# A change to a kernel

A Trainium2 kernel in raw Bass. Each change is traced through the code before it is run; then its result is given, and at the end why.

## The inputs

From the reference program:

~~~python
kernel_name = 'mk_adaln_ffn_d2_seqx_r4_a8d453'
~~~

The reference program's inputs, by name, type and shape:

~~~text
x: float32 [16, 256, 256]
cond_1024: float32 [16, 256]
L0_cond_router_W: float32 [512, 8]
L0_cond_router_bias: float32 [8]
L0_cond_w1: float32 [256, 512]
L0_cond_w3: float32 [256, 512]
L0_cond_w2: float32 [512, 256]
L0_cond_W1e: float32 [8, 256, 256]
L0_cond_W2e: float32 [8, 256, 256]
L0_ffn_gamma: float32 [256]
L0_ffn_beta: float32 [256]
L0_ffn_w_q: float32 [2048, 256]
L0_ffn_keys: float32 [8, 64, 2, 128]
L0_ffn_key_in: float32 [4096, 256]
L0_ffn_key_out: float32 [4096, 256]
L1_cond_Wx: float32 [256, 1024]
L1_cond_Wh: float32 [256, 1024]
L1_cond_b: float32 [1024]
L1_ffn_ln1_g: float32 [256]
L1_ffn_ln1_b: float32 [256]
L1_ffn_w_qkv: float32 [256, 768]
L1_ffn_b_qkv: float32 [768]
L1_ffn_w_o: float32 [256, 256]
L1_ffn_b_o: float32 [256]
L1_ffn_ln2_g: float32 [256]
L1_ffn_ln2_b: float32 [256]
L1_ffn_gate_w: float32 [256, 8]
L1_ffn_gate_b: float32 [8]
L1_ffn_W1: float32 [8, 256, 1024]
L1_ffn_b1: float32 [8, 1024]
L1_ffn_W2: float32 [8, 1024, 256]
L1_ffn_b2: float32 [8, 256]
~~~

## The kernel

This version passes the check below. Parts that the changes do not touch are left out, as marked.

~~~python
import concourse.bass as bass
from concourse import mybir
from contextlib import ExitStack
NB, T, D = 16, 256, 256
N = NB * T
class Program:
    def __init__(self, nc, ctx):
        self.nc, self.ctx = nc, ctx
        self.q = {k: [] for k in ("tensor", "vector", "scalar", "gpsimd", "sync")}
        self.sem = {k: ctx.enter_context(nc.semaphore("s_" + k)) for k in self.q}
        self.count = {k: 0 for k in self.q}
        self.seen = {k: {} for k in self.q}
        self.nsem = 0
        self.dma_count = {}
        self.dsems = []
    def wait(self, eng, after):
        for tok in after:
            if tok is None:
                continue
            sem, v = tok
            if self.seen[eng].get(id(sem), 0) < v:
                self.seen[eng][id(sem)] = v
                self.q[eng].append(lambda e, sem=sem, v=v: e.wait_ge(sem, v))
    def op(self, eng, f, *after, sig=True):
        self.wait(eng, after)
        if not sig:
            self.q[eng].append(f)
            return None
        self.count[eng] += 1
        s = self.sem[eng]
        self.q[eng].append(lambda e: f(e).then_inc(s, 1))
        return (s, self.count[eng])
    def new_sem(self, name):
        s = self.ctx.enter_context(self.nc.semaphore(name))
        self.dma_count[id(s)] = 0
        self.dsems.append(s)
        return s
    def dma(self, eng, out, in_, sem, *after):
        self.wait(eng, after)
        self.dma_count[id(sem)] += 16
        self.q[eng].append(lambda e: e.dma_start(out, in_).then_inc(sem, 16))
        return (sem, self.dma_count[id(sem)])
    def emit(self, block):
        for name in self.q:
            def body(e, items=self.q[name]):
                for f in items:
                    f(e)
            start = {"tensor": block.tensor, "vector": block.vector, "scalar": block.scalar,
                            "gpsimd": block.gpsimd, "sync": block.sync}[name]
            start(body)
class Arena:
    def __init__(self, t, words):
        self.t, self.words, self.at = t, words, 0
    def take(self, *dims, dt=None):
        n = 1
        for d in dims:
            n *= d
        half = dt is not None and mybir.dt.size(dt) == 2
        w = (n + 1) // 2 if half else n
        w = (w + 7) // 8 * 8
        v = self.t[:, self.at:self.at + w]
        self.at += w
        assert self.at <= self.words, (self.at, self.words)
        if dt is not None:
            v = v.bitcast(dt)
        v = v[:, 0:n]
        if len(dims) == 2:
            v = v.rearrange("p (a b) -> p a b", a=dims[0])
        elif len(dims) == 3:
            v = v.rearrange("p (a b c) -> p a b c", a=dims[0], b=dims[1])
        elif len(dims) == 4:
            v = v.rearrange("p (a b c d) -> p a b c d", a=dims[0], b=dims[1], c=dims[2])
        return v
def build(nc, I, out, dbg=None):
    f32, f16, u32 = mybir.dt.float32, mybir.dt.float16, mybir.dt.uint32
    ALU, ACT, AX = mybir.AluOpType, mybir.ActivationFunctionType, mybir.AxisListType
    WORDS = 53200
    ctx = ExitStack()
    with ctx:
        P = Program(nc, ctx)
        arena = Arena(ctx.enter_context(nc.sbuf_tensor("arena", [128, WORDS], f32)), WORDS)
        ps = ctx.enter_context(nc.psum_tensor("ps", [128, 4096], f32))
        x1d = nc.dram_tensor("x1_scratch", [T, NB, D], f32, kind="Internal").ap()
        x2d = nc.dram_tensor("x2_scratch", [32, 128, D], f32, kind="Internal").ap()
        xsd = nc.dram_tensor("xs_scratch", [9216, D], f32, kind="Internal").ap()
        ysd = nc.dram_tensor("ys_scratch", [9216, D], f32, kind="Internal").ap()
        op, dma = P.op, P.dma
        take = arena.take
        def take_at(at, *dims, dt=None):
            keep, arena.at = arena.at, at
            v = take(*dims, dt=dt)
            arena.at = keep
            return v
        def bank(b, n=1):
            return ps[:, 512 * b:512 * (b + n)]
        free = [()] * 8
        def mm(o, l, r, start, stop, *after, sig=False):
            return op("tensor", lambda e: e.matmul(o, l, r, start=start, stop=stop), *after, sig=sig)
        def tr(o, i, *after, sig=False):
            return op("tensor", lambda e: e.transpose(o, i, ident), *after, sig=sig)
        def act(o, i, fn, *after, bias=0.0, scale=1.0, acc=None):
            if acc is None:
                return op("scalar", lambda e: e.activation(o, i, fn, bias=bias, scale=scale), *after)
            return op("scalar", lambda e: e.activation(o, i, fn, bias=bias, scale=scale, accum_out=acc), *after)
        def tt(o, a, b, alu, *after):
            return op("vector", lambda e: e.tensor_tensor(o, a, b, alu), *after)
        def ts(o, a, s1, s2, o0, o1, *after):
            if o1 is None:
                return op("vector", lambda e: e.tensor_scalar(o, a, s1, None, o0), *after)
            return op("vector", lambda e: e.tensor_scalar(o, a, s1, s2, o0, o1), *after)
        def stt(o, a, s, b, o0, o1, *after):
            return op("vector", lambda e: e.scalar_tensor_tensor(o, a, s, b, o0, o1), *after)
        def cp(o, i, *after):
            return op("vector", lambda e: e.tensor_copy(o, i), *after)
        def red(o, i, alu, *after, neg=False):
            return op("vector", lambda e: e.tensor_reduce(o, i, AX.X, alu, negate=neg), *after)
        def mx8(o, i, *after):
            return op("vector", lambda e: e.max(o, i), *after)
        def ix8(o, m, v, *after):
            return op("vector", lambda e: e.max_index(o, m, v), *after)
        def recip(o, i, *after):
            return op("vector", lambda e: e.reciprocal(o, i), *after)
        def load(tile, name, *after, eng="sync"):
            s = P.new_sem("l_" + name)
            return dma(eng, tile, I[name], s, *after)
        def barrier():
            toks = [(P.sem[k], P.count[k]) for k in P.q if P.count[k]]
            for k in P.q:
                P.wait(k, toks)
        ident = take(128)
        t_id = load(ident, "ident")
        iota8 = take(8)
        t_i8 = load(iota8, "iota8")
        epst = take(1)
        t_eps = op("vector", lambda e: e.memset(epst, 1e-5))
        base = arena.at
# ... lines 137 to 141 left out
        def finish():
            P.wait("sync", [(v, P.dma_count[id(v)]) for v in P.dsems])
            P.emit(ctx.enter_context(nc.Block()))
        xcT = take(2, N)
# ... lines 146 to 150 left out
        w1, w3, w2 = take(2, 512), take(2, 512), take(4, 256)
        t_xT = {}
        def load_x(s, *after):
            t_xT[s] = dma("sync", xT[s % 2], I["xT"][:, :, 512 * s:512 * (s + 1)], s_xT[s % 2], *after)
# ... lines 155 to 159 left out
        TL = take(8)
# ... lines 161 to 172 left out
        free[0] = (t_TL,)
# ... lines 174 to 265 left out
        for k in P.q:
            P.wait(k, [t_zero])
        barrier()
        arena.at = after_a
# ... lines 270 to 292 left out
        wq, kT, Wh = take(16, 256), take(16, 64), take(2, 1024)
# ... lines 294 to 312 left out
        arena.at = mark
# ... lines 314 to 317 left out
        G = take(32, 128)
        X = take(128, 64, dt=f16)
# ... lines 320 to 328 left out
        Z = take(3, 2, 64)
# ... lines 330 to 342 left out
        free = [()] * 8
        V = {"X_read": None, "G": [None] * 16, "out": [None] * 16, "xW": [None, None], "xW_read": [None, None],
             "xr": {}, "x1s": [None, None], "x1_read": [None, None]}
        NBLK = 32
        def gdense(blk, jp):
            b = 2 + jp % 2
            for i in range(2):
                for k in range(2):
                    t = mm(bank(b)[:, 128 * i:128 * i + 128], kin[:, k, 2 * jp + i, :], xcT[:, k, 128 * blk:128 * blk + 128],
                           k == 0, k == 1, t_kin, *free[b], sig=(i == 1 and k == 1))
            V["G"][jp] = act(G[:, 2 * jp:2 * jp + 2, :], bank(b)[:, 0:256].rearrange("p (a b) -> p a b", a=2), ACT.Gelu,
                             t, V["out"][jp])
            free[b] = (V["G"][jp],)
        def sim_xn(blk):
            n0 = 128 * blk
            for c in range(2):
                V["xn"] = act(xn[:, c, :], xcT[:, c, n0:n0 + 128], ACT.Identity, t_ab, V.get("xn_read"),
                              bias=b_[:, c:c + 1], scale=a_[:, c:c + 1])
        def sim_mm(h):
            for k in range(2):
                t = mm(bank(h), xn[:, k, :], Kc[:, k, 512 * h:512 * h + 512], k == 0, k == 1, V["xn"], t_Kc,
                       *free[h], sig=(k == 1))
            V["xn_read"] = V["sim"] = t
# ... lines 366 to 403 left out
            def dup(v):
                return v.unsqueeze(1).to_broadcast([128, 2, 64])
# ... lines 406 to 425 left out
        def xbuild():
            for i in range(4):
                t3 = tt(X[:, 32 * i:32 * i + 32, :], iot, xh16[:, i].unsqueeze(1).to_broadcast([128, 32, 64]),
                        ALU.is_equal, V["sp"], t_iot, V["X_read"])
                yield 1
            t3 = tt(Y12[:, 1], iot, xl16.unsqueeze(1).to_broadcast([128, 32, 64]), ALU.is_equal, V["sp"])
            yield 1
            for i in range(2):
                t3 = tt(Y12[:, i], Y12[:, 1], wv[:, i].unsqueeze(1).to_broadcast([128, 32, 64]), ALU.mult, t3)
                yield 1
            V["X"] = t3
# ... lines 437 to 449 left out
        def outmm(jp):
            for j in (2 * jp, 2 * jp + 1):
                t = mm(bank(7)[:, 0:256], G[:, j, :], kout[:, j, :], j == 0, j == 31, V["A"], t_kout, *free[7],
                       sig=(j % 2 == 1))
            V["out"][jp] = t
        def x1_add(blk):
            bb = blk % 2
            t_x1 = tt(x1[:, bb], bank(7)[:, 0:256], xr[:, bb], ALU.add, V["out"][15], V["xr"][blk], V["x1s"][bb],
                      V["x1_read"][bb])
            V["x1s"][bb] = dma("sync", x1d[8 * blk:8 * blk + 8].rearrange("t b d -> (t b) d"), x1[:, bb], s_x1[bb], t_x1)
            if blk + 2 < NBLK:
                V["xr"][blk + 2] = dma("sync", xr[:, bb, :], I["xtb"][blk + 2], s_xr[bb], t_x1)
            V["x1"] = t_x1
        def x1_tr(blk):
            bb, n0 = blk % 2, 128 * blk
            for c in range(2):
                t = tr(bank(7)[:, 256 + 128 * c:384 + 128 * c], x1[:, bb, 128 * c:128 * c + 128], V["x1"], sig=(c == 1))
            V["x1_read"][bb] = t
            V["x1T"] = act(xcT[:, :, n0:n0 + 128], bank(7)[:, 256:512].rearrange("p (a b) -> p a b", a=2), ACT.Copy, t)
            free[7] = (V["x1"], V["x1T"])
        def xw(blk, hb):
            n0 = 128 * blk
            for c in range(4):
                for k in range(2):
                    t = mm(bank(7)[:, 128 * c:128 * c + 128], Wx[:, k, 512 * hb + 128 * c:512 * hb + 128 * c + 128],
                           xcT[:, k, n0:n0 + 128], k == 0, k == 1, V["x1T"], *free[7], sig=(k == 1 and c == 3))
            o = xW[:, blk % 2, :, 4 * hb:4 * hb + 4, :]
            t = tt(o, bank(7).rearrange("p (c t b) -> p t c b", c=4, b=16),
                   lb[:, 4 * hb:4 * hb + 4].unsqueeze(1).unsqueeze(3).to_broadcast([128, 8, 4, 16]), ALU.add, t,
                   V["xW_read"][blk % 2])
            free[7] = (t,)
            V["xW"][blk % 2] = t
        L = {"h": None, "c": t_c}
        def split_h(src, n, after):
            t = cp(h3[:, n, :, 0], src, after)
            L["h1"] = t
            t = tt(hr, src, h3[:, n, :, 0], ALU.subtract, t)
            t2 = cp(h3[:, n, :, 1], hr, t)
            L["h3"] = tt(h3[:, n, :, 2], hr, h3[:, n, :, 1], ALU.subtract, t2)
# ... lines 489 to 518 left out
        def drive(gen, steps, total):
            at, every = 0.0, total / max(1, len(steps))
            steps = list(steps)
            for w in gen:
                at += w
                while steps and at >= every:
                    at -= every
                    step(steps.pop(0))
            for s_ in steps:
                step(s_)
        def run(gen):
            for _ in gen:
                pass
# ... lines 532 to 577 left out
        ZAT = 9
# ... lines 579 to 587 left out
        for t_ in range(8 * NBLK - 8, 8 * NBLK):
            step(t_)
        t_x1s = list(V["x1s"])
        barrier()
        if dbg:
            dma("sync", dbg["hT"], xcT, P.new_sem("dbg1"))
        if dbg and dbg.get('upto') == 3:
            return finish()
        arena.at = after_a
        hall = take(32, 256)
        lnp = take(4, 2)
        qkv_at = arena.at
        wqkv, wo = take(2, 768), take(2, 256)
        bqk, msk = take(4), take(8)
        bv, bo = take(256), take(256)
        t_l = [load(lnp, "ln"), load(wqkv, "wqkv"), load(wo, "wo"), load(bqk, "bqk"), load(msk, "mask"), load(bv, "bv"),
               load(bo, "bo")]
        stt6, mv1, rstd = take(32, 6), take(32, 2), take(32)
        free = [()] * 8
        hT = xcT.rearrange("p c (t b) -> p c t b", b=16)
        for m in range(32):
            q, thf = m // 2, m % 2
            b = m % 4
            for c in range(2):
                t = tr(bank(b)[:, 128 * c:128 * c + 128], hT[:, c, 128 * thf:128 * thf + 128, q], *free[b],
                       sig=(c == 1))
            t = act(hall[:, m], bank(b)[:, 0:256], ACT.Copy, t, scale=0.5)
            free[b] = (t,)
            t = op("vector", lambda e, m=m: e.bn_stats(stt6[:, m], hall[:, m]), t)
            t = op("vector", lambda e, m=m: e.bn_aggr(mv1[:, m], stt6[:, m]), t)
        t = act(rstd, mv1[:, :, 1], ACT.Sqrt, t, t_eps, bias=epst)
        t_rstd = recip(rstd, rstd, t)
        barrier()
        arena_m = arena.at
        xh = take(2, 256)
        h1T = take(2, 256)
        qT, kT_ = [take(2, 256) for _ in range(2)], take(2, 256)
        kM = [take(16, 256) for _ in range(2)]
        vv = [take(2, 256) for _ in range(2)]
        NP = 4
        Pp = [take(2, 256) for _ in range(NP)]
        PT = [take(4, 128) for _ in range(NP)]
        nm = [take(2) for _ in range(NP)]
        sm = [take(2, 16) for _ in range(2)]
        rs = take(2, 16)
        on, oT = take(2, 256), take(2, 256)
        free = [()] * 8
        R = {k: None for k in ("xh", "h1T", "kT", "on", "oT")}
        Q = {"q": [None, None], "k": [None, None], "v": [None, None], "S": [None, None], "PV": [None, None],
             "rs": [None, None]}
        def pre(sq):
            i = sq % 2
            for j in range(2):
                m = 2 * sq + j
                t = ts(xh[:, j], hall[:, m], mv1[:, m, 0:1], rstd[:, m:m + 1], ALU.subtract, ALU.mult, t_rstd, R["xh"])
            yield
            for c in range(2):
                for j in range(2):
                    t1 = tr(bank(0)[:, 256 * c + 128 * j:256 * c + 128 * j + 128], xh[:, j, 128 * c:128 * c + 128], t,
                            *free[0], sig=(j == 1))
            R["xh"] = t1
            for c in range(2):
                t_n = act(h1T[:, c], bank(0)[:, 256 * c:256 * c + 256], ACT.Identity, t1, *t_l, R["h1T"],
                          bias=lnp[:, 1, c:c + 1], scale=lnp[:, 0, c:c + 1])
            free[0] = (t_n,)
            yield
            for c in (2, 3, 0, 1):
                for k in range(2):
                    t = mm(bank(0)[:, 0:256], wqkv[:, k, 128 * c:128 * c + 128], h1T[:, k], k == 0, k == 1, t_n,
                           *free[0], sig=(k == 1))
                if c < 2:
                    t = ts(qT[i][:, c], bank(0)[:, 0:256], bqk[:, c:c + 1], 0.25, ALU.add, ALU.mult, t, Q["S"][i])
                else:
                    t = act(kT_[:, c - 2], bank(0)[:, 0:256], ACT.Identity, t, R["kT"], bias=bqk[:, c:c + 1])
                    t_k = t
                free[0] = (t,)
                yield
            Q["q"][i] = t
            for h in range(16):
                t = op("gpsimd", lambda e, h=h: e.tensor_scalar(kM[i][:, h], kT_[:, h // 8], msk[:, h % 8:h % 8 + 1], None,
                                                                ALU.mult), t_k, Q["S"][i])
            Q["k"][i] = R["kT"] = t
            for j in range(2):
                for k in range(2):
                    t = mm(bank(0)[:, 0:256], h1T[:, k, 128 * j:128 * j + 128], wqkv[:, k, 512:768], k == 0, k == 1,
                           *free[0], sig=(k == 1))
                R["h1T"] = t
                t = tt(vv[i][:, j], bank(0)[:, 0:256], bv, ALU.add, t, Q["PV"][i])
                free[0] = (t,)
                yield
            Q["v"][i] = t
        def post(sq):
            i = sq % 2
            t = recip(rs, sm[i], Q["rs"][i])
            for qb in range(2):
                t_on = tt(on[:, qb].rearrange("p (a b) -> p a b", a=16),
                          bank(6 + i)[:, 256 * qb:256 * qb + 256].rearrange("p (a b) -> p a b", a=16),
                          rs[:, qb].unsqueeze(2).to_broadcast([128, 16, 16]), ALU.mult, t, Q["PV"][i], R["on"])
            free[6 + i] = (t_on,)
            yield
            yield
            for c in range(2):
                for j in range(2):
                    t1 = tr(bank(1)[:, 256 * c + 128 * j:256 * c + 128 * j + 128], on[:, j, 128 * c:128 * c + 128], t_on,
                            *free[1], sig=(j == 1))
            R["on"] = t1
            t_oT = act(oT, bank(1).rearrange("p (a b) -> p a b", a=2), ACT.Copy, t1, R["oT"])
            free[1] = (t_oT,)
            yield
            for j in range(2):
                for k in range(2):
                    t = mm(bank(1)[:, 256 * j:256 * j + 256], oT[:, k, 128 * j:128 * j + 128], wo[:, k], k == 0, k == 1,
                           t_oT, *free[1], sig=(k == 1))
            R["oT"] = t
            yield
            for j in range(2):
                m = 2 * sq + j
                t1 = tt(hall[:, m], bank(1)[:, 256 * j:256 * j + 256], hall[:, m], ALU.add, t)
                free[1] = (t1,)
                t1 = tt(hall[:, m], hall[:, m], bo, ALU.add, t1)
                t1 = op("vector", lambda e, m=m: e.bn_stats(stt6[:, m], hall[:, m]), t1)
                op("vector", lambda e, m=m: e.bn_aggr(mv1[:, m], stt6[:, m]), t1)
                yield
        t_e, t_pt, t_tr, t_pv = {}, {}, {}, {}
        def scores(n):
            sq, qb, p_ = n // 16, n // 8 % 2, n % 8
            i, c, b = sq % 2, p_ // 4, 2 + n % 2
            t = mm(bank(b), qT[i][:, c, 128 * qb:128 * qb + 128], kM[i][:, 2 * p_:2 * p_ + 2].rearrange("p a b -> p (a b)"),
                   True, True, Q["q"][i], Q["k"][i], *free[b], sig=True)
            if n % 16 == 15:
                Q["S"][i] = t
            nm_ = nm[n % NP]
            t1 = red(nm_, bank(b).rearrange("p (a b) -> p a b", a=2), ALU.max, t, t_e.get(n - NP), neg=True)
            for hh in range(2):
                t2 = act(Pp[n % NP][:, hh], bank(b)[:, 256 * hh:256 * hh + 256], ACT.Exp, t1, t_tr.get(n - NP),
                         Q["rs_read"][i], bias=nm_[:, hh:hh + 1], acc=sm[i][:, qb, 2 * p_ + hh:2 * p_ + hh + 1])
            free[b] = (t2,)
            t_e[n] = t2
            if n % 16 == 15:
                Q["rs"][i] = t2
        Q["rs_read"] = [None, None]
        def transposes(n):
            b = 4 + n % 2
            for a in range(4):
                t = tr(bank(b)[:, 128 * a:128 * a + 128], Pp[n % NP][:, a // 2, 128 * (a % 2):128 * (a % 2) + 128], t_e[n],
                       *free[b], sig=(a == 3))
            t_tr[n] = t
            t_pt[n] = cp(PT[n % NP], bank(b).rearrange("p (a b) -> p a b", a=4), t, t_pv.get(n - NP))
            free[b] = (t_pt[n],)
        def values(n):
            sq, qb, p_ = n // 16, n // 8 % 2, n % 8
            i = sq % 2
            for a in range(4):
                h, kb = 2 * p_ + a // 2, a % 2
                t = mm(bank(6 + i)[:, 256 * qb + 16 * h:256 * qb + 16 * h + 16], PT[n % NP][:, a],
                       vv[i][:, kb, 16 * h:16 * h + 16], kb == 0, kb == 1, t_pt[n], Q["v"][i], *free[6 + i], sig=(a == 3))
            t_pv[n] = t
            if n % 16 == 15:
                Q["PV"][i] = t
        for _ in pre(0):
            pass
        NU = 16 * 16
# ... lines 750 to 763 left out
                        pass
                    gq = post((n - 3) // 16)
            next(gp, None)
            next(gq, None)
        for _ in gq:
            pass
        barrier()
        if dbg and dbg.get('upto') == 4:
            return finish()
        NBK = 72
        Wr1, Wr2 = take_at(arena_m, 8, 2048), take_at(arena_m + 16384, 8, 2048)
        s_w = [P.new_sem(f"ew{i}") for i in range(2)]
        for e in range(8):
            t_w1 = dma("sync", Wr1[:, e], I["W1"][:, e].rearrange("p a b -> p (a b)"), s_w[0])
            t_w2 = dma("sync", Wr2[:, e], I["W2"][:, e].rearrange("p a b -> p (a b)"), s_w[1])
        arena.at = qkv_at
        gw, gb_ = take(2, 8), take(8)
        b1, b2 = take(8, 8), take(256)
        tri, ones = take(128), take(128)
        i72 = take(72)
        t_g = [load(gw, "gate_w", eng="scalar"), load(gb_, "gate_b", eng="scalar"), load(b1, "b1", eng="scalar"),
               load(b2[0:8], "b2", eng="scalar"), load(tri, "tri", eng="scalar"), load(i72, "iota72", eng="scalar")]
        t_one = op("vector", lambda e: e.memset(ones, 1.0))
        slot, g12, eid = take(2, 32, dt=u32), take(2, 32), take(72, dt=u32)
        assert arena.at <= qkv_at + 2048
        arena.at = base
        xh = [take(256) for _ in range(2)]
        h2 = [take(2, 128) for _ in range(2)]
        lgt, mm8, ii8, ii8f = take(32, 8), take(32, 8), take(32, 8, dt=u32), take(32, 8)
        o1, o2, oo, ew = take(32, 8), take(32, 8), take(32, 8), take(32, 8)
        dd = take(32)
        ewT = take(2, 128)
        cum, tot, pre_ = take(32, 8), take(32, 8), take(32, 8)
        cnt8, cntu, nb8, end8 = take(8), take(8, dt=u32), take(8), take(8)
        cmp_ = take(72, 8)
        sf = take(2, 32)
        eidf = take(72)
        xb = [take(256) for _ in range(4)]
        assert arena.at <= after_a
        free = [()] * 8
        t = act(rstd, mv1[:, :, 1], ACT.Sqrt, bias=epst)
        t_rstd = recip(rstd, rstd, t)
        t_xr2, t_h2r = [None, None], [None, None]
        for m in range(32):
            x_ = xh[m % 2]
            t = ts(x_, hall[:, m], mv1[:, m, 0:1], rstd[:, m:m + 1], ALU.subtract, ALU.mult, t_rstd, t_xr2[m % 2])
            b = m % 2
            for c in range(2):
                t1 = tr(bank(b)[:, 128 * c:128 * c + 128], x_[:, 128 * c:128 * c + 128], t, *free[b], sig=(c == 1))
            t_xr2[m % 2] = t1
            for c in range(2):
                t2 = act(h2[b][:, c], bank(b)[:, 128 * c:128 * c + 128], ACT.Identity, t1, t_h2r[b],
                         bias=lnp[:, 3, c:c + 1], scale=lnp[:, 2, c:c + 1])
            free[b] = (t2,)
            for k in range(2):
                t = mm(bank(2)[:, 8 * m:8 * m + 8], h2[b][:, k], gw[:, k], k == 0, k == 1, t2, *t_g, sig=(k == 1))
            t_h2r[b] = t
        t = tt(lgt, bank(2)[:, 0:256].rearrange("p (a b) -> p a b", b=8), gb_.unsqueeze(1).to_broadcast([128, 32, 8]),
               ALU.add, t)
        for m in range(32):
            t1 = mx8(mm8[:, m], lgt[:, m], t)
        for m in range(32):
            t2 = ix8(ii8[:, m], mm8[:, m], lgt[:, m], t1)
        t = cp(ii8f, ii8, t2)
        io = iota8.unsqueeze(1).to_broadcast([128, 32, 8])
        t2 = tt(o1, ii8f[:, :, 0:1].to_broadcast([128, 32, 8]), io, ALU.is_equal, t)
        t2 = tt(o2, ii8f[:, :, 1:2].to_broadcast([128, 32, 8]), io, ALU.is_equal, t)
        t_oo = tt(oo, o1, o2, ALU.add, t2)
        oof = oo.rearrange("p a b -> p (a b)")
        t = mm(bank(3)[:, 0:256], tri, oof, True, True, t_oo, sig=True)
        t3 = mm(bank(4)[:, 0:256], ones, oof, True, True, t_oo, t_one, sig=True)
        g1, g2 = g12[:, 0], g12[:, 1]
        t1 = tt(dd, mm8[:, :, 1], mm8[:, :, 0], ALU.subtract, t_oo)
        t1 = act(g2, dd, ACT.Exp, t1)
        t_cum = cp(cum, bank(3)[:, 0:256].rearrange("p (a b) -> p a b", b=8), t)
        t_tot = cp(tot, bank(4)[:, 0:256].rearrange("p (a b) -> p a b", b=8), t3)
        for e in range(8):
            t = op("vector", lambda v, e=e: v.tensor_tensor_scan(pre_[:, :, e], ones[:, 0:32], tot[:, :, e], 0.0, ALU.mult,
                                                                 ALU.add), t_tot, t_one)
        t = ts(cnt8, pre_[:, 31, :], 127.0, None, ALU.add, None, t)
        t = cp(cntu, cnt8, t)
        t = ts(cntu, cntu, 7, None, ALU.logical_shift_right, None, t)
        t = cp(nb8, cntu, t)
        t_end = op("vector", lambda v: v.tensor_tensor_scan(end8, ones[:, 0:8], nb8, 0.0, ALU.mult, ALU.add), t)
        t = tt(nb8, end8, nb8, ALU.subtract, t_end)
        t = ts(nb8, nb8, 128.0, None, ALU.mult, None, t)
        t = tt(pre_, pre_, tot, ALU.subtract, t)
        t = tt(cum, cum, pre_, ALU.add, t)
        t = tt(cum, cum, nb8.unsqueeze(1).to_broadcast([128, 32, 8]), ALU.add, t)
        for i, o_ in enumerate((o1, o2)):
            t2 = tt(pre_, cum, o_, ALU.mult, t)
            t = red(sf[:, i], pre_, ALU.add, t2)
        t_slot = cp(slot, sf, t)
        t = tt(cmp_, end8.unsqueeze(1).to_broadcast([128, 72, 8]), i72.unsqueeze(2).to_broadcast([128, 72, 8]), ALU.is_le,
               t_slot)
        t = red(eidf, cmp_, ALU.add, t)
        t = ts(eidf, eidf, 7.0, None, ALU.min, None, t)
        t_eid = cp(eid, eidf, t)
        t1 = ts(g1, g2, 1.0, None, ALU.add, None, t1)
        t1 = recip(g1, g1, t1)
        t1 = tt(g2, g2, g1, ALU.mult, t1)
        t2 = tt(o1, o1, g1.unsqueeze(2).to_broadcast([128, 32, 8]), ALU.mult, t1)
        t2 = tt(o2, o2, g2.unsqueeze(2).to_broadcast([128, 32, 8]), ALU.mult, t2)
        t_ewt = tt(ew, o1, o2, ALU.add, t2)
        s_i = [P.new_sem(f"xi{i}") for i in range(4)]
        s_o = [P.new_sem(f"xo{i}") for i in range(4)]
        s_sc = P.new_sem("scatter")
        t_er = [None, None]
        t_o = [None] * 4
        t_sc = None
        for m in range(32):
            t_n = ts(xh[m % 2], hall[:, m], mv1[:, m, 0:1], rstd[:, m:m + 1], ALU.subtract, ALU.mult, t_rstd, *t_xr2)
            b, i = m % 2, m % 4
            q, thf = m // 2, m % 2
            t = tr(bank(b)[0:8, 0:128], ew[:, m], t_ewt, *free[b], sig=True)
            t = act(ewT[0:8, b], bank(b)[0:8, 0:128], ACT.Copy, t, t_er[b])
            free[b] = (t,)
            t = mm(bank(5 + b)[:, 0:256], ewT[0:8, b], b2[0:8], True, True, t, *free[5 + b], *t_g, sig=True)
            t_er[b] = t
            t_x = dma("scalar", xb[i], x1d[128 * thf:128 * thf + 128, q, :], s_i[i], t_o[i])
            t = tt(xb[i], bank(5 + b)[:, 0:256], xb[i], ALU.add, t, t_x)
            free[5 + b] = (t,)
            t = tt(xb[i], xb[i], hall[:, m], ALU.add, t)
            t_o[i] = dma("scalar", x2d[m], xb[i], s_o[i], t)
            t = cp(hall[:, m], xh[m % 2], t, t_n)
            for k in range(2):
                P.wait("gpsimd", (t, t_slot, t_zero))
                P.dma_count[id(s_sc)] += 16
                P.q["gpsimd"].append(lambda e, m=m, k=k: e.indirect_dma_start(
                    xsd, bass.IndirectOffsetOnAxis(ap=slot[:, k, m:m + 1], axis=0), hall[:, m], None).then_inc(s_sc, 16))
        t_sc = (s_sc, P.dma_count[id(s_sc)])
        t_x2 = list(t_o)
        for k in P.q:
            P.wait(k, [t_sc, *t_x2])
        barrier()
        arena.at = base
        Wb1, Wb2 = [take(2, 1024) for _ in range(2)], [take(8, 256) for _ in range(2)]
        assert arena.at <= after_a
        arena.at = after_a
        NX = 4
        xs = [take(256) for _ in range(NX)]
        hb = [take(2, 128) for _ in range(2)]
        hid = [take(8, 128) for _ in range(2)]
        yb = [take(256) for _ in range(NX)]
        bb1 = [take(8) for _ in range(2)]
        assert arena.at <= after_a + 8192
        s_xs = [P.new_sem(f"xs{i}") for i in range(NX)]
        s_y = [P.new_sem(f"y{i}") for i in range(NX)]
        free = [()] * 8
        E = {"xs": {}, "xsr": [None] * NX, "w": {}, "w1r": [None, None], "w2r": [None, None], "br": [(), ()],
             "hb": {}, "hbr": [None, None], "hid": {}, "hidr": [None, None], "y": [None] * NX}
        def xs_load(n):
            E["xs"][n] = dma("sync", xs[n % NX], xsd[128 * n:128 * n + 128, :], s_xs[n % NX], E["xsr"][n % NX], t_sc)
        def copies(n):
            i = n % 2
            P.wait("vector", (t_w1, t_eid, E["w1r"][i], *E["br"][i]))
            P.wait("scalar", (t_w2, t_eid, E["w2r"][i]))
            hold = {}
            def first(e):
                hold["r"] = e.value_load(eid[0:1, n:n + 1], min_val=0, max_val=7)
                return e.tensor_copy(Wb1[i].rearrange("p a b -> p (a b)").unsqueeze(1), Wr1[:, bass.ds(hold["r"], 1)])
            def second(e):
                r = e.value_load(eid[0:1, n:n + 1], min_val=0, max_val=7)
                return e.activation(Wb2[i].rearrange("p a b -> p (a b)").unsqueeze(1), Wr2[:, bass.ds(r, 1)], ACT.Copy)
            op("vector", first)
            t = op("vector", lambda e: e.tensor_copy(bb1[i].unsqueeze(1), b1[:, bass.ds(hold["r"], 1)]))
            E["w"][n] = (t, op("scalar", second))
        def head(n):
            i = n % 2
            for c in range(2):
                t = tr(bank(i)[:, 128 * c:128 * c + 128], xs[n % NX][:, 128 * c:128 * c + 128], E["xs"][n], *free[i],
                       sig=(c == 1))
            E["xsr"][n % NX] = t
            for c in range(2):
                E["hb"][n] = act(hb[i][:, c], bank(i)[:, 128 * c:128 * c + 128], ACT.Identity, t, E["hbr"][i],
                                 bias=lnp[:, 3, c:c + 1], scale=lnp[:, 2, c:c + 1])
            free[i] = (E["hb"][n],)
        def up(n):
            i = n % 2
            for f in range(8):
                b = 2 + 2 * i + f // 4
                o = bank(b)[:, 128 * (f % 4):128 * (f % 4) + 128]
                for k in range(2):
                    t = mm(o, Wb1[i][:, k, 128 * f:128 * f + 128], hb[i][:, k], k == 0, k == 1, E["w"][n][0], E["hb"][n],
                           *free[b], sig=(k == 1))
                if f == 3:
                    for g in range(4):
                        t1 = ts(hid[i][:, g], bank(b)[:, 128 * g:128 * g + 128], bb1[i][:, g:g + 1], 0.0, ALU.add, ALU.max,
                                t, E["hidr"][i])
                    free[b] = (t1,)
                if f == 7:
                    for g in range(4):
                        t2 = act(hid[i][:, 4 + g], bank(b)[:, 128 * g:128 * g + 128], ACT.Relu, t, E["hidr"][i], E["w"][n][0],
                                 bias=bb1[i][:, 4 + g:5 + g])
                    free[b] = (t2,)
            E["w1r"][i] = E["hbr"][i] = t
            E["br"][i] = (t1, t2)
            E["hid"][n] = (t1, t2)
        def down(n):
            i = n % 2
            o = bank(6 + i)[:, 0:256]
            for f in range(8):
                t = mm(o, hid[i][:, f], Wb2[i][:, f], f == 0, f == 7, *E["hid"][n], E["w"][n][1], *free[6 + i], sig=(f == 7))
            E["w2r"][i] = E["hidr"][i] = t
            t = cp(yb[n % NX], o, t, E["y"][n % NX])
            free[6 + i] = (t,)
            E["y"][n % NX] = dma("sync", ysd[128 * n:128 * n + 128, :], yb[n % NX], s_y[n % NX], t)
        for n in range(3):
            xs_load(n)
        copies(0)
        copies(1)
        head(0)
        for n in range(NBK + 1):
            if n < NBK:
                if n + 1 < NBK:
                    head(n + 1)
                up(n)
            if n:
                down(n - 1)
            if n and n + 1 < NBK:
                copies(n + 1)
            if n + 3 < NBK:
                xs_load(n + 3)
        t_ys = list(E["y"])
        NG = 4
        ya = [take(2, 256) for _ in range(NG)]
        xo = [take(256) for _ in range(NG)]
        s_g = [P.new_sem(f"g{i}") for i in range(NG)]
        s_x2 = [P.new_sem(f"x2{i}") for i in range(NG)]
        s_out = [P.new_sem(f"out{i}") for i in range(NG)]
        t_gr, t_out = [None] * NG, [None] * NG
        for m in range(32):
            q, thf = m // 2, m % 2
            i = m % NG
            for k in range(2):
                P.wait("gpsimd", (t_gr[i], *t_ys))
                P.dma_count[id(s_g[i])] += 16
                P.q["gpsimd"].append(lambda e, m=m, k=k, i=i: e.indirect_dma_start(
                    ya[i][:, k], None, ysd, bass.IndirectOffsetOnAxis(ap=slot[:, k, m:m + 1], axis=0)).then_inc(s_g[i], 16))
            t_y = (s_g[i], P.dma_count[id(s_g[i])])
            t = dma("sync", xo[i], x2d[m], s_x2[i], t_out[i], *t_x2)
            t = stt(xo[i], ya[i][:, 0], g12[:, 0, m:m + 1], xo[i], ALU.mult, ALU.add, t, t_y)
            t = stt(xo[i], ya[i][:, 1], g12[:, 1, m:m + 1], xo[i], ALU.mult, ALU.add, t)
            t_gr[i] = t
            t_out[i] = dma("sync", out[q, 128 * thf:128 * thf + 128, :], xo[i], s_out[i], t)
        finish()
def layout(i):
    import numpy as np
    def kp(a, k):
        return np.ascontiguousarray(a.reshape(k, 128, *a.shape[1:]).swapaxes(0, 1))
    def rep(a):
        return np.ascontiguousarray(np.broadcast_to(a.reshape(1, -1), (128, a.size)))
    x = i["x"]
    cond = i["cond_1024"]
    cT = kp(np.ascontiguousarray(cond.T), 2)
    d = {
        "xT": kp(np.ascontiguousarray(x.transpose(2, 1, 0)).reshape(256, N), 2),
        "xtb": np.ascontiguousarray(x.transpose(1, 0, 2)).reshape(32, 128, 256),
        "condT": np.ascontiguousarray(np.tile(cT, (1, 1, 8))),
        "h0T": cT,
        "rW": kp(i["L0_cond_router_W"], 4),
        "rb": rep(i["L0_cond_router_bias"]),
        "w1": kp(i["L0_cond_w1"], 2), "w3": kp(i["L0_cond_w3"], 2), "w2": kp(i["L0_cond_w2"], 4),
        "W1e": np.ascontiguousarray(i["L0_cond_W1e"].reshape(8, 2, 128, 256).transpose(2, 0, 1, 3)),
        "W2e": np.ascontiguousarray(i["L0_cond_W2e"].reshape(8, 2, 128, 256).transpose(2, 0, 1, 3)),
        "gamma": np.ascontiguousarray(i["L0_ffn_gamma"].reshape(2, 128).T),
        "beta": np.ascontiguousarray(i["L0_ffn_beta"].reshape(2, 128).T),
        "wq": kp(i["L0_ffn_w_q"], 16),
        "keysT": np.ascontiguousarray(i["L0_ffn_keys"].transpose(3, 2, 0, 1).reshape(128, 16, 64)),
        "kinT": np.ascontiguousarray(i["L0_ffn_key_in"].reshape(128, 32, 2, 128).transpose(3, 2, 1, 0)),
        "kout": i["L0_ffn_key_out"].reshape(128, 32, 256),
        "Wx": kp(i["L1_cond_Wx"], 2), "Wh": kp(i["L1_cond_Wh"], 2),
        "lb": np.ascontiguousarray(i["L1_cond_b"].reshape(8, 128).T),
        "ln": np.ascontiguousarray(np.stack([i["L1_ffn_ln1_g"], i["L1_ffn_ln1_b"], i["L1_ffn_ln2_g"], i["L1_ffn_ln2_b"]])
                                   .reshape(4, 2, 128).transpose(2, 0, 1)),
        "wqkv": kp(i["L1_ffn_w_qkv"], 2),
        "bqk": np.ascontiguousarray(i["L1_ffn_b_qkv"][:512].reshape(4, 128).T),
        "bv": rep(i["L1_ffn_b_qkv"][512:]),
        "wo": kp(i["L1_ffn_w_o"], 2), "bo": rep(i["L1_ffn_b_o"]),
        "gate_w": kp(i["L1_ffn_gate_w"], 2), "gate_b": rep(i["L1_ffn_gate_b"]),
        "W1": np.ascontiguousarray(i["L1_ffn_W1"].reshape(8, 2, 128, 1024).transpose(2, 0, 1, 3)),
        "b1": np.ascontiguousarray(i["L1_ffn_b1"].reshape(8, 8, 128).transpose(2, 0, 1)),
        "W2": np.ascontiguousarray(i["L1_ffn_W2"].reshape(8, 8, 128, 256).transpose(2, 0, 1, 3)),
        "b2": i["L1_ffn_b2"],
        "ident": np.eye(128, dtype=np.float32),
        "tri": np.triu(np.ones((128, 128), np.float32), 1),
        "iota72": np.tile(np.arange(72, dtype=np.float32), (128, 1)),
        "iota8": np.tile(np.arange(8, dtype=np.float32), (128, 1)),
        "iota32": np.ascontiguousarray(np.broadcast_to(np.arange(32, dtype=np.float16)[None, :, None], (128, 32, 64))),
        "mask": (np.arange(128)[:, None] // 16 == np.arange(8)[None, :]).astype(np.float32),
    }
    return d
def kernel(**inputs):
# ... lines 1057 to 1061 left out
    for name, a in layout({k: np.asarray(v) for k, v in inputs.items()}).items():
        a = np.ascontiguousarray(a)
        arrays[f"in_{name}"] = a
        ins[name] = nc.dram_tensor(f"in_{name}", a.shape, mybir.dt.from_np(a.dtype), kind="ExternalInput").ap()
    out = nc.dram_tensor("out_0", (NB, T, D), mybir.dt.float32, kind="ExternalOutput").ap()
# ... lines 1067 to 1070 left out
~~~

## The check

Each version is built for the chip and then run in the instruction-level simulator with its race detector on. The run must end, and the outputs must be finite and agree with the reference within bounds. A version can fail by a data race, a semaphore race, a deadlock, NaN or inf, wrong values, a read of memory that it has not written, or a refusal by the build. The simulator fills memory that was never written with NaN and refuses most reads of bytes that still belong to an earlier tile.

## Change 1, to the kernel above

~~~diff
--- before.py
+++ after.py
@@ -602,6 +602,9 @@
         bv, bo = take(256), take(256)
         t_l = [load(lnp, "ln"), load(wqkv, "wqkv"), load(wo, "wo"), load(bqk, "bqk"), load(msk, "mask"), load(bv, "bv"),
                load(bo, "bo")]
+        gw, gb_ = take(2, 8), take(8)
+        t_g = [load(gw, "gate_w"), load(gb_, "gate_b")]
+        lgt = take(32, 8)
         stt6, mv1, rstd = take(32, 6), take(32, 2), take(32)
         free = [()] * 8
         hT = xcT.rearrange("p c (t b) -> p c t b", b=16)
@@ -631,8 +634,14 @@
         sm = [take(2, 16) for _ in range(2)]
         rs = take(2, 16)
         on, oT = take(2, 256), take(2, 256)
+        h2 = take(2, 256)
+        NXB = 4
+        xb = [take(256) for _ in range(NXB)]
+        s_i = [P.new_sem(f"xi{i}") for i in range(NXB)]
+        s_o = [P.new_sem(f"xo{i}") for i in range(NXB)]
+        t_xo = [None] * NXB
         free = [()] * 8
-        R = {k: None for k in ("xh", "h1T", "kT", "on", "oT")}
+        R = {k: None for k in ("xh", "h1T", "kT", "on", "oT", "h2")}
         Q = {"q": [None, None], "k": [None, None], "v": [None, None], "S": [None, None], "PV": [None, None],
              "rs": [None, None]}
         def pre(sq):
@@ -700,14 +709,47 @@
                            t_oT, *free[1], sig=(k == 1))
             R["oT"] = t
             yield
+            t_x = []
+            for j in range(2):
+                x = (2 * sq + j) % NXB
+                t_x.append(dma("sync", xb[x], x1d[128 * j:128 * j + 128, sq, :], s_i[x], t_xo[x], *t_x1s))
             for j in range(2):
                 m = 2 * sq + j
+                x = m % NXB
                 t1 = tt(hall[:, m], bank(1)[:, 256 * j:256 * j + 256], hall[:, m], ALU.add, t)
                 free[1] = (t1,)
                 t1 = tt(hall[:, m], hall[:, m], bo, ALU.add, t1)
-                t1 = op("vector", lambda e, m=m: e.bn_stats(stt6[:, m], hall[:, m]), t1)
-                op("vector", lambda e, m=m: e.bn_aggr(mv1[:, m], stt6[:, m]), t1)
+                t2 = op("vector", lambda e, m=m: e.bn_stats(stt6[:, m], hall[:, m]), t1)
+                t3 = tt(xb[x], xb[x], hall[:, m], ALU.add, t1, t_x[j])
+                t_xo[x] = dma("sync", x2d[m], xb[x], s_o[x], t3)
+                t1 = op("vector", lambda e, m=m: e.bn_aggr(mv1[:, m], stt6[:, m]), t2)
                 yield
+            m = 2 * sq
+            t1 = act(rstd[:, m:m + 2], mv1[:, m:m + 2, 1], ACT.Sqrt, t1, bias=epst)
+            t1 = recip(rstd[:, m:m + 2], rstd[:, m:m + 2], t1)
+            for m in (2 * sq, 2 * sq + 1):
+                t2 = ts(hall[:, m], hall[:, m], mv1[:, m, 0:1], rstd[:, m:m + 1], ALU.subtract, ALU.mult, t1)
+            yield
+            yield
+            for c in range(2):
+                for j in range(2):
+                    t = tr(bank(1)[:, 256 * c + 128 * j:256 * c + 128 * j + 128], hall[:, 2 * sq + j, 128 * c:128 * c + 128],
+                           t2, *free[1], sig=(j == 1))
+            for c in range(2):
+                t1 = act(h2[:, c], bank(1)[:, 256 * c:256 * c + 256], ACT.Identity, t, R["h2"],
+                         bias=lnp[:, 3, c:c + 1], scale=lnp[:, 2, c:c + 1])
+            free[1] = (t1,)
+            yield
+            for j in range(2):
+                for k in range(2):
+                    t = mm(bank(1)[:, 8 * j:8 * j + 8], h2[:, k, 128 * j:128 * j + 128], gw[:, k], k == 0, k == 1, t1, *t_g,
+                           *free[1], sig=(j == 1 and k == 1))
+            R["h2"] = t
+            t = tt(lgt[:, 2 * sq:2 * sq + 2], bank(1)[:, 0:16].rearrange("p (a b) -> p a b", b=8),
+                   gb_.unsqueeze(1).to_broadcast([128, 2, 8]), ALU.add, t)
+            free[1] = (t,)
+            Q["lg"] = t
+            yield
         t_e, t_pt, t_tr, t_pv = {}, {}, {}, {}
         def scores(n):
             sq, qb, p_ = n // 16, n // 8 % 2, n % 8
@@ -767,6 +809,10 @@
             next(gq, None)
         for _ in gq:
             pass
+        t_lg = Q["lg"]
+        t_x2 = list(t_xo)
+        for k in P.q:
+            P.wait(k, t_x2)
         barrier()
         if dbg and dbg.get('upto') == 4:
             return finish()
@@ -777,49 +823,25 @@
             t_w1 = dma("sync", Wr1[:, e], I["W1"][:, e].rearrange("p a b -> p (a b)"), s_w[0])
             t_w2 = dma("sync", Wr2[:, e], I["W2"][:, e].rearrange("p a b -> p (a b)"), s_w[1])
         arena.at = qkv_at
-        gw, gb_ = take(2, 8), take(8)
-        b1, b2 = take(8, 8), take(256)
+        b1 = take(8, 8)
         tri, ones = take(128), take(128)
         i72 = take(72)
-        t_g = [load(gw, "gate_w", eng="scalar"), load(gb_, "gate_b", eng="scalar"), load(b1, "b1", eng="scalar"),
-               load(b2[0:8], "b2", eng="scalar"), load(tri, "tri", eng="scalar"), load(i72, "iota72", eng="scalar")]
+        t_g = [load(b1, "b1", eng="scalar"), load(tri, "tri", eng="scalar"), load(i72, "iota72", eng="scalar")]
         t_one = op("vector", lambda e: e.memset(ones, 1.0))
         slot, g12, eid = take(2, 32, dt=u32), take(2, 32), take(72, dt=u32)
         assert arena.at <= qkv_at + 2048
         arena.at = base
-        xh = [take(256) for _ in range(2)]
-        h2 = [take(2, 128) for _ in range(2)]
-        lgt, mm8, ii8, ii8f = take(32, 8), take(32, 8), take(32, 8, dt=u32), take(32, 8)
-        o1, o2, oo, ew = take(32, 8), take(32, 8), take(32, 8), take(32, 8)
+        mm8, ii8, ii8f = take(32, 8), take(32, 8, dt=u32), take(32, 8)
+        o1, o2, oo = take(32, 8), take(32, 8), take(32, 8)
         dd = take(32)
-        ewT = take(2, 128)
         cum, tot, pre_ = take(32, 8), take(32, 8), take(32, 8)
         cnt8, cntu, nb8, end8 = take(8), take(8, dt=u32), take(8), take(8)
         cmp_ = take(72, 8)
         sf = take(2, 32)
         eidf = take(72)
-        xb = [take(256) for _ in range(4)]
         assert arena.at <= after_a
         free = [()] * 8
-        t = act(rstd, mv1[:, :, 1], ACT.Sqrt, bias=epst)
-        t_rstd = recip(rstd, rstd, t)
-        t_xr2, t_h2r = [None, None], [None, None]
-        for m in range(32):
-            x_ = xh[m % 2]
-            t = ts(x_, hall[:, m], mv1[:, m, 0:1], rstd[:, m:m + 1], ALU.subtract, ALU.mult, t_rstd, t_xr2[m % 2])
-            b = m % 2
-            for c in range(2):
-                t1 = tr(bank(b)[:, 128 * c:128 * c + 128], x_[:, 128 * c:128 * c + 128], t, *free[b], sig=(c == 1))
-            t_xr2[m % 2] = t1
-            for c in range(2):
-                t2 = act(h2[b][:, c], bank(b)[:, 128 * c:128 * c + 128], ACT.Identity, t1, t_h2r[b],
-                         bias=lnp[:, 3, c:c + 1], scale=lnp[:, 2, c:c + 1])
-            free[b] = (t2,)
-            for k in range(2):
-                t = mm(bank(2)[:, 8 * m:8 * m + 8], h2[b][:, k], gw[:, k], k == 0, k == 1, t2, *t_g, sig=(k == 1))
-            t_h2r[b] = t
-        t = tt(lgt, bank(2)[:, 0:256].rearrange("p (a b) -> p a b", b=8), gb_.unsqueeze(1).to_broadcast([128, 32, 8]),
-               ALU.add, t)
+        t = t_lg
         for m in range(32):
             t1 = mx8(mm8[:, m], lgt[:, m], t)
         for m in range(32):
@@ -830,7 +852,7 @@
         t2 = tt(o2, ii8f[:, :, 1:2].to_broadcast([128, 32, 8]), io, ALU.is_equal, t)
         t_oo = tt(oo, o1, o2, ALU.add, t2)
         oof = oo.rearrange("p a b -> p (a b)")
-        t = mm(bank(3)[:, 0:256], tri, oof, True, True, t_oo, sig=True)
+        t = mm(bank(3)[:, 0:256], tri, oof, True, True, t_oo, *t_g, sig=True)
         t3 = mm(bank(4)[:, 0:256], ones, oof, True, True, t_oo, t_one, sig=True)
         g1, g2 = g12[:, 0], g12[:, 1]
         t1 = tt(dd, mm8[:, :, 1], mm8[:, :, 0], ALU.subtract, t_oo)
@@ -862,39 +884,16 @@
         t1 = ts(g1, g2, 1.0, None, ALU.add, None, t1)
         t1 = recip(g1, g1, t1)
         t1 = tt(g2, g2, g1, ALU.mult, t1)
-        t2 = tt(o1, o1, g1.unsqueeze(2).to_broadcast([128, 32, 8]), ALU.mult, t1)
-        t2 = tt(o2, o2, g2.unsqueeze(2).to_broadcast([128, 32, 8]), ALU.mult, t2)
-        t_ewt = tt(ew, o1, o2, ALU.add, t2)
-        s_i = [P.new_sem(f"xi{i}") for i in range(4)]
-        s_o = [P.new_sem(f"xo{i}") for i in range(4)]
         s_sc = P.new_sem("scatter")
-        t_er = [None, None]
-        t_o = [None] * 4
-        t_sc = None
+        P.wait("gpsimd", (t_slot, t_zero))
         for m in range(32):
-            t_n = ts(xh[m % 2], hall[:, m], mv1[:, m, 0:1], rstd[:, m:m + 1], ALU.subtract, ALU.mult, t_rstd, *t_xr2)
-            b, i = m % 2, m % 4
-            q, thf = m // 2, m % 2
-            t = tr(bank(b)[0:8, 0:128], ew[:, m], t_ewt, *free[b], sig=True)
-            t = act(ewT[0:8, b], bank(b)[0:8, 0:128], ACT.Copy, t, t_er[b])
-            free[b] = (t,)
-            t = mm(bank(5 + b)[:, 0:256], ewT[0:8, b], b2[0:8], True, True, t, *free[5 + b], *t_g, sig=True)
-            t_er[b] = t
-            t_x = dma("scalar", xb[i], x1d[128 * thf:128 * thf + 128, q, :], s_i[i], t_o[i])
-            t = tt(xb[i], bank(5 + b)[:, 0:256], xb[i], ALU.add, t, t_x)
-            free[5 + b] = (t,)
-            t = tt(xb[i], xb[i], hall[:, m], ALU.add, t)
-            t_o[i] = dma("scalar", x2d[m], xb[i], s_o[i], t)
-            t = cp(hall[:, m], xh[m % 2], t, t_n)
             for k in range(2):
-                P.wait("gpsimd", (t, t_slot, t_zero))
                 P.dma_count[id(s_sc)] += 16
                 P.q["gpsimd"].append(lambda e, m=m, k=k: e.indirect_dma_start(
                     xsd, bass.IndirectOffsetOnAxis(ap=slot[:, k, m:m + 1], axis=0), hall[:, m], None).then_inc(s_sc, 16))
         t_sc = (s_sc, P.dma_count[id(s_sc)])
-        t_x2 = list(t_o)
         for k in P.q:
-            P.wait(k, [t_sc, *t_x2])
+            P.wait(k, [t_sc])
         barrier()
         arena.at = base
         Wb1, Wb2 = [take(2, 1024) for _ in range(2)], [take(8, 256) for _ in range(2)]
@@ -906,28 +905,30 @@
         hid = [take(8, 128) for _ in range(2)]
         yb = [take(256) for _ in range(NX)]
         bb1 = [take(8) for _ in range(2)]
+        b2r = take(8, 256)
         assert arena.at <= after_a + 8192
+        t_b2 = load(b2r, "b2")
         s_xs = [P.new_sem(f"xs{i}") for i in range(NX)]
         s_y = [P.new_sem(f"y{i}") for i in range(NX)]
         free = [()] * 8
-        E = {"xs": {}, "xsr": [None] * NX, "w": {}, "w1r": [None, None], "w2r": [None, None], "br": [(), ()],
+        E = {"xs": {}, "xsr": [None] * NX, "w1": {}, "w2": {}, "w1r": [None, None], "w2r": [None, None], "br": [(), ()],
              "hb": {}, "hbr": [None, None], "hid": {}, "hidr": [None, None], "y": [None] * NX}
         def xs_load(n):
             E["xs"][n] = dma("sync", xs[n % NX], xsd[128 * n:128 * n + 128, :], s_xs[n % NX], E["xsr"][n % NX], t_sc)
-        def copies(n):
+        reg = {}
+        def copy1(n):
             i = n % 2
-            P.wait("vector", (t_w1, t_eid, E["w1r"][i], *E["br"][i]))
-            P.wait("scalar", (t_w2, t_eid, E["w2r"][i]))
-            hold = {}
             def first(e):
-                hold["r"] = e.value_load(eid[0:1, n:n + 1], min_val=0, max_val=7)
-                return e.tensor_copy(Wb1[i].rearrange("p a b -> p (a b)").unsqueeze(1), Wr1[:, bass.ds(hold["r"], 1)])
+                reg[n] = e.value_load(eid[0:1, n:n + 1], min_val=0, max_val=7)
+                return e.tensor_copy(Wb1[i].rearrange("p a b -> p (a b)").unsqueeze(1), Wr1[:, bass.ds(reg[n], 1)])
+            op("vector", first, t_w1, t_eid, E["w1r"][i], *E["br"][i])
+            E["w1"][n] = op("vector", lambda e: e.tensor_copy(bb1[i].unsqueeze(1), b1[:, bass.ds(reg[n], 1)]))
+        def copy2(n):
+            i = n % 2
             def second(e):
                 r = e.value_load(eid[0:1, n:n + 1], min_val=0, max_val=7)
                 return e.activation(Wb2[i].rearrange("p a b -> p (a b)").unsqueeze(1), Wr2[:, bass.ds(r, 1)], ACT.Copy)
-            op("vector", first)
-            t = op("vector", lambda e: e.tensor_copy(bb1[i].unsqueeze(1), b1[:, bass.ds(hold["r"], 1)]))
-            E["w"][n] = (t, op("scalar", second))
+            E["w2"][n] = op("scalar", second, t_w2, t_eid, E["w2r"][i])
         def head(n):
             i = n % 2
             for c in range(2):
@@ -944,7 +945,7 @@
                 b = 2 + 2 * i + f // 4
                 o = bank(b)[:, 128 * (f % 4):128 * (f % 4) + 128]
                 for k in range(2):
-                    t = mm(o, Wb1[i][:, k, 128 * f:128 * f + 128], hb[i][:, k], k == 0, k == 1, E["w"][n][0], E["hb"][n],
+                    t = mm(o, Wb1[i][:, k, 128 * f:128 * f + 128], hb[i][:, k], k == 0, k == 1, E["w1"][n], E["hb"][n],
                            *free[b], sig=(k == 1))
                 if f == 3:
                     for g in range(4):
@@ -953,7 +954,7 @@
                     free[b] = (t1,)
                 if f == 7:
                     for g in range(4):
-                        t2 = act(hid[i][:, 4 + g], bank(b)[:, 128 * g:128 * g + 128], ACT.Relu, t, E["hidr"][i], E["w"][n][0],
+                        t2 = act(hid[i][:, 4 + g], bank(b)[:, 128 * g:128 * g + 128], ACT.Relu, t, E["hidr"][i], E["w1"][n],
                                  bias=bb1[i][:, 4 + g:5 + g])
                     free[b] = (t2,)
             E["w1r"][i] = E["hbr"][i] = t
@@ -963,29 +964,30 @@
             i = n % 2
             o = bank(6 + i)[:, 0:256]
             for f in range(8):
-                t = mm(o, hid[i][:, f], Wb2[i][:, f], f == 0, f == 7, *E["hid"][n], E["w"][n][1], *free[6 + i], sig=(f == 7))
+                t = mm(o, hid[i][:, f], Wb2[i][:, f], f == 0, f == 7, *E["hid"][n], E["w2"][n], *free[6 + i], sig=(f == 7))
             E["w2r"][i] = E["hidr"][i] = t
-            t = cp(yb[n % NX], o, t, E["y"][n % NX])
+            t = op("vector", lambda e: e.tensor_tensor(yb[n % NX].unsqueeze(1), o.unsqueeze(1), b2r[:, bass.ds(reg[n], 1)],
+                                                       ALU.add), t, t_b2, E["y"][n % NX])
             free[6 + i] = (t,)
             E["y"][n % NX] = dma("sync", ysd[128 * n:128 * n + 128, :], yb[n % NX], s_y[n % NX], t)
         for n in range(3):
             xs_load(n)
-        copies(0)
-        copies(1)
+        copy1(0)
         head(0)
         for n in range(NBK + 1):
             if n < NBK:
                 if n + 1 < NBK:
                     head(n + 1)
+                    copy1(n + 1)
+                copy2(n)
                 up(n)
             if n:
                 down(n - 1)
-            if n and n + 1 < NBK:
-                copies(n + 1)
             if n + 3 < NBK:
                 xs_load(n + 3)
         t_ys = list(E["y"])
-        NG = 4
+        arena.at = base
+        NG = 8
         ya = [take(2, 256) for _ in range(NG)]
         xo = [take(256) for _ in range(NG)]
         s_g = [P.new_sem(f"g{i}") for i in range(NG)]
@@ -1044,7 +1046,7 @@
         "W1": np.ascontiguousarray(i["L1_ffn_W1"].reshape(8, 2, 128, 1024).transpose(2, 0, 1, 3)),
         "b1": np.ascontiguousarray(i["L1_ffn_b1"].reshape(8, 8, 128).transpose(2, 0, 1)),
         "W2": np.ascontiguousarray(i["L1_ffn_W2"].reshape(8, 8, 128, 256).transpose(2, 0, 1, 3)),
-        "b2": i["L1_ffn_b2"],
+        "b2": rep(i["L1_ffn_b2"]).reshape(128, 8, 256),
         "ident": np.eye(128, dtype=np.float32),
         "tri": np.triu(np.ones((128, 128), np.float32), 1),
         "iota72": np.tile(np.arange(72, dtype=np.float32), (128, 1)),
~~~

### Trace

1. The hunks in order:
   - Attention setup: `gw`, `gb_`, `lgt` taken; two loads on sync.
   - `h2`, four `xb`, semaphores `xi*`, `xo*`.
   - `post`: x1d load, xb add, x2d store, sqrt, in-place normalisation, transposes and gate matmuls in bank 1, logits.
   - Tail of attention: waits on `t_x2`.
   - Routing: old `xh`, `h2`, `ew`, b2 matmul and loop removed.
   - Scatter: one wait ahead of 64 scatters.
   - Experts: `b2r`, `reg`, `copy1`, `copy2`, bias add in `down`.
   - Tail: `arena.at = base`, `NG = 8`. Layout: b2 replicated.

2. Space. The new takes before `arena_m` are 16+8+256 = 280 words. From `after_a`: hall 8192, lnp 8, wqkv and wo 2048, bqk and msk 16, bv and bo 512, new 280, stt6/mv1/rstd 192+64+32. That is 11344, and with Wr1 and Wr2 (32768) it is 44112. `base` is 128+8+8 = 144 and `xcT` is 8192, so if `after_a` directly follows, it is 8336 and the end is 52448 of 53200: 752 words (3008 bytes) spare. The line setting `after_a` is left out; the printed takes fit. Attention's own buffers grow to roughly 18600 words above `arena_m`, far below the weights' 32768.

3. Does the routing region overwrite `lgt` or `rstd`? From `qkv_at`: 64+128+128+72+64+64+72 = 592 words, inside dead `wqkv`. `lgt` starts past `qkv_at`+2576. `Wr1` starts at `arena_m`, above it. `lgt` survives.

4. `post(0)`. Loads go to xb[0], xb[1] with `t_xo` None and `*t_x1s`; each of the two x1 stores tokens is a cumulative value on its own semaphore, so all x1d rows have landed. The xb add waits `t1, t_x[j]`, and the x2d store waits `t3`. For sq=2, m=4 uses xb[0]: its load waits `t_xo[0]`=16 on xo0. That load is then awaited by the add before the next xo0 increment. Each semaphore therefore has one DMA in flight, which the Trainium skill's DMA page asks for. For sq=15, xb[2] and xb[3] act alike.

5. In-place hall write: can it pass the xb add or bn_stats? Vector order is add j=0, stats, xb add, aggr, then j=1. The sqrt waits the last aggr, which has a larger Vector count than every earlier reader. `recip` waits the sqrt and the `ts` waits `recip`. The scalar write of `rstd[:, m:m+2]` also follows `pre(sq)`'s reads, earlier in the same Vector count; later `pre` calls read other columns. This is by semaphore value, not by queue order, so the skill's warning about same-engine read-after-write is met.

6. Bank 1. `wo` results are read by both adds, with `free[1]` ending at j=1's. The four transposes wait `t2` (the later ts, which covers the earlier) and that token. The activations wait the last transpose, set `free[1]`, and the gate matmuls wait `t1`. Groups at columns 0:8 and 8:16 are opened in sequence: j=0 is complete before j=1's start clears the bank's bits, which the PSUM page says leaves data alone. The logits add waits the final matmul; `gb_` is covered because that matmul waited `*t_g`. `h2` is reused after `R["h2"]`. The next `post` sees `free[1]=(t,)`. `h2[:, k, 128*j:...]` holds feature chunk k and token half j, matching `gw[:, k]`.

7. Driver of the generators, partly left out: the printed `pass` before `gq = post((n - 3) // 16)` and the final `for _ in gq` drain it. `post` now has ten or so yields against 16 units per sequence. `t_g` is rebound only after the drain.

8. End of attention. Every queue waits all four `t_xo` and then the barrier, so Wr2's load cannot meet a store still reading xb, and x2d is complete.

9. Values. x2d formerly held x1 + hall + Σ gate·b2. Now b2 is added to each expert row before the gates g1, g2 multiply it: the same sum. `rep(...)` gives [128,2048], reshaped to [128,8,256], as `b2r`. Normalised hall is the same row that was scattered before.

10. Routing waits. `t = t_lg` is the last logits token on Vector and covers all earlier ones. `tri` is awaited by `*t_g`; i72 and b1 follow through `t_cum`'s wait on that matmul. The lost `t1` after `g2*g1` is covered by the barrier before g12 is read.

11. Scatter. Hall was finished before the barrier, slot by `t_slot`, xsd zeros by `t_zero`. `s_sc` is awaited only at 64·16 = 1024, when every increment is in, so no partial value is trusted. All queues wait it before hall's bytes are reused.

12. Expert region: 1024+512+2048+1024+16+2048 = 6672 ≤ 8192. `load(b2r, "b2")` is issued on sync after the `t_sc` wait, and `down` waits `t_b2`.

13. Expert loop order. n=0: head(1), copy1(1), copy2(0), up(0). n=1: head(2), then copy1(2), which waits w1r[0] and br[0] from up(0), already queued. copy2(2) at n=2 waits w2r[0] from down(0), queued at n=1. n=71: no copy1, copy2(71) waits down(69), queued at n=70. n=72: down(71). No wait points at something later in its own chain, so no cycle. bb1[i] is rewritten only after both readers in `br`.

14. `reg[n]` is set in Vector's emission by copy1(n) before down(n)'s lambda uses it; n is the function's argument. copy1(n+1) precedes down(n-1), so about three values live at once. Is it a stale register? The value is what `value_load` returns, and the printed passing code already used it in a second instruction. The added input is PSUM `o` with SBUF b2r, so one PSUM tensor input, fp32, shapes [128,1,256] throughout: legal.

15. Tail: ya is base..+4096 (both Wb1), xo +4096..+6144 (Wb2[0]). The gathers wait `*t_ys`, which includes store 71, after down(71), after up(71). The xo loads wait only `*t_x2` and None; could they hit Wb2[0] while down(70) reads it? They sit on sync behind store 71, whose wait on down(71)'s Vector add is executed first; that add follows down(70)'s final matmul. Matmuls complete in program order by the TensorE page. For m≥8, `t_gr[i]` and `t_out[i]` guard the slots. Twelve more semaphores are modest.

16. Forecast: no fault stands out. The riskiest access is the xo load over Wb2[0], closed by the y store's wait in `E["y"][n % NX] = dma("sync", ysd[...], ..., t)`. What remains open is the unseen `after_a` and register handling of `reg`. A pass is expected.

Verdict before the run: it passes the check (chance of passing: 85 in 100).

### Result

The version passed the check.

## Why change 1 passed

A near version failed with a data race:

~~~text
RaceCondition: Single-core race (core 0)
READ(x1_scratch) without proper synchronization with prior op WRITE(x1_scratch) that updates x10 to 256, but this READ only waited on x10 >= 240. Both are SDMA packets (numbered per (queue, engine) ring, over the whole run, in the order their producers registered them): prior is packets on HWDGE queue of SP (qSPDynamicHW) engines 0,1,2,3,4,5,6,7,8,9,10,11,12,13,14,15 (#91 on engine 0); current is packets on HWDGE queue of SP (qSPDynamicHW) engines 0,1,2,3,4,5,6,7,8,9,10,11,12,13,14,15 (#103 on engine 0): the two DMAs spray these bytes over their engines differently (or the simulator does not k [cut]
[cut]
~~~

From that version to this one:

~~~diff
--- before.py
+++ after.py
@@ -713,5 +713,5 @@
             for j in range(2):
                 x = (2 * sq + j) % NXB
-                t_x.append(dma("sync", xb[x], x1d[128 * j:128 * j + 128, sq, :], s_i[x], t_xo[x]))
+                t_x.append(dma("sync", xb[x], x1d[128 * j:128 * j + 128, sq, :], s_i[x], t_xo[x], *t_x1s))
             for j in range(2):
                 m = 2 * sq + j
~~~

The weakest point is the new read of `x1d` in `post`. The blocks' rows are stored by `V["x1s"][bb] = dma("sync", x1d[...], x1[:, bb], s_x1[bb], t_x1)`, 16 stores on each of two semaphores, so each ends at 16 × 16 = 256. `barrier()` collects only `P.sem` counts and says nothing about the completion of a DMA that no engine has waited for. The last store on a semaphore is awaited by no later `x1_add`. That add's own guard, `V["x1s"][bb]`, reaches only the store before it, 15 × 16 = 240.

The near version lacks `*t_x1s` on the load, and its message shows exactly this: the write takes x10 to 256, the read waited for 240. Block 30 or 31 is the likely writer. Both DMAs sit on the SP queue, but the Trainium skill's DMA page states that one queue does not order a read after an earlier DMA's write; only the full completion count does. Here `*t_x1s` puts both 256 waits on sync before the first load, and every later load follows them on that queue.

The old kernel also read `x1d`, on `scalar`, with only `t_o[i]` and no printed use of `t_x1s`. What ordered it is not traced here.

On a chip. No chip run of this version is shown, and a pass in the simulator leaves that open.

The trace in hindsight. The forecast was right. Step 4 decided it: it names `*t_x1s` as what makes all x1d rows land before the loads. It did not note that `barrier()` omits DMA counts, nor the 240 against 256, and step 16 ranked the `xo` load as riskiest instead. The sums were recounted: 11344, 52448 with 752 words spare, 18560 for attention, 592, 6672, ten yields, 1024 on `s_sc`. Step 2 rested on the unseen `after_a` and step 7 on left-out driver lines; the pass settles the space and the draining, and in the simulator the use of `reg`.

To carry over. When a change moves a read of a DRAM scratch tensor to an earlier phase or another queue, check that some wait orders it after the last writing DMA on every semaphore used (that DMA's full count is the direct one), since a barrier built from engine counts, when no engine has waited for that DMA, and a shared queue do not by themselves supply that.
